# Two-layer cross-attention with an image-prompt branch and residual updates

A Trainium2 kernel in raw Bass, and a series of changes to it. Each change is traced through the code, then its result is given.

The kernel runs 16 batches through two attention layers as 32 batch indices, software-pipelined over steps -4 to 33; each engine works through its own step list, in which an offset says which batch a stage handles. PE forms queries, keys, scores, weighted values and output projections in `ps`, ACT exponentiates and copies, DVE reduces, multiplies and normalises, Pool runs the image-prompt arithmetic, and SP moves data. Queries and keys are stacked as bf16 parts, and four extra rows carry the negated row maxima, so one matmul yields shifted scores. Engines meet through semaphores, most of whose counts are computed from the batch index. `bank_users` plans the shared PSUM banks ahead of time, and `claim_bank` makes PE wait until the bank's previous fill has been consumed.

## The inputs

The reference program's inputs, by name, type and shape:

~~~text
x: float32 [16, 256, 160]
ctx_2048: float32 [16, 64, 256]
fside_S_0: float32 [256]
L0_xattn_W_q: float32 [160, 160]
L0_xattn_W_k: float32 [256, 160]
L0_xattn_W_v: float32 [256, 160]
L0_xattn_W_k_ip: float32 [256, 160]
L0_xattn_W_v_ip: float32 [256, 160]
L0_xattn_W_out: float32 [160, 160]
L0_xattn_b_out: float32 [160]
L1_xattn_Wq: float32 [160, 160]
L1_xattn_Wk: float32 [160, 256]
L1_xattn_Wv: float32 [160, 256]
L1_xattn_Wk_ip: float32 [160, 256]
L1_xattn_Wv_ip: float32 [160, 256]
L1_xattn_Wo: float32 [160, 160]
L1_xattn_bo: float32 [160]
~~~

## The kernel

This version passes the check below. Parts that the changes do not touch are left out, as marked.

~~~python
from contextlib import ExitStack
import numpy as np
import concourse.bass as bass
from concourse import mybir
F32 = mybir.dt.float32
BF16 = mybir.dt.bfloat16
ALU = mybir.AluOpType
ACT = mybir.ActivationFunctionType
AX_X = mybir.AxisListType.X
B, S, C, E, T = 16, 256, 160, 256, 64
H, D = 20, 8
N_IP = 4
PAIRS, R = H // 2, 2 * D
HC = C // 2
HP = PAIRS // 2
ROWS = B * S
NT = (T - N_IP, T)
M2 = (2 * NT[0], 2 * NT[1])
SCALE = float(D) ** -0.5
EPS2 = 1e-24
SEM_SCALE = 0.5
Q_PARTS = (0, 0, 0, 1, 1, 2)
K_PARTS = (0, 1, 2, 0, 1, 0)
KR = 16 * len(Q_PARTS)
KM = KR + 4
V_COLS, NUM0, SUM0, QUAD0, VW_COLS = 16, 16, 24, 26, 32
KE = 2
IP_ROW = 32
Z1 = IP_ROW + H * N_IP
STEPS_UNROLLED = 4
N_G = 2 * B
# ... lines 32 to 56 left out
class At:
    def __init__(self, base, i=None):
        self.base, self.i = base, i
    def n(self, mul=1, add=0):
        v = self.base * mul + add
        return v if self.i is None else self.i * (STEPS_UNROLLED * mul) + v
    def block(self, mul=1, add=0):
        v = self.base // 2 * mul + add
        return v if self.i is None else self.i * (STEPS_UNROLLED // 2 * mul) + v
    def plus(self, k):
        return At(self.base + k, self.i)
    @property
    def layer(self):
        return self.base // B
def need(eng, sem, n):
    if not isinstance(n, int) or n > 0:
        eng.wait_ge(sem, n)
def fixed(eng, v):
    return v if isinstance(v, int) else eng.snap(v)
PE_STEP = [
    [("sc", 1, 0), ("sc", 1, 1), ("sc", 1, 2), ("sc", 1, 3), ("sc", 1, 4), ("mt", 1, 0), ("q", 3, 0), ("vk", 1, 0),
     ("setup", 2, 0), ("keys1", 2, 0)],
    [("st", 0, 0), ("st", 0, 1), ("q", 3, 0), ("ot", -1, 0), ("u", 0, 0), ("st", 0, 2), ("vk", 1, 0),
     ("ot", -1, 1), ("u", 0, 1), ("sc", 1, 0), ("st", 0, 3), ("u", 0, 2), ("sc", 1, 1), ("pv", 0, 0), ("st", 0, 4),
     ("zt", -2, 0), ("vw", -1, 0), ("u", 0, 3), ("sc", 1, 2), ("quad", 0, 0), ("sc", 1, 3), ("u", 0, 4),
     ("sc", 1, 4), ("pv", 0, 1), ("y", -2, 0), ("mt", 1, 0), ("quad", 0, 1), ("pv", 0, 2), ("quad", 0, 2)],
    [("st", 0, 0), ("st", 0, 1), ("sc", 1, 0), ("sc", 1, 1), ("st", 0, 2), ("q", 3, 0), ("sc", 1, 2), ("sc", 1, 3),
     ("ot", -1, 0), ("st", 0, 3), ("ot", -1, 1), ("pv", 0, 0), ("zt", -2, 0), ("sc", 1, 4), ("st", 0, 4),
     ("vk", 1, 0), ("pv", 0, 1), ("mt", 1, 0), ("vw", -1, 0), ("y", -2, 0), ("pv", 0, 2)]]
ACT_STEP = [
    [("mtev", 1, 0), ("kh", 3, 0), ("km", 3, 0), ("qh", 3, 0), ("qm", 3, 0), ("setup", 2, 0), ("iplen", 2, 0),
     ("keys1", 2, 0)],
    [("exp", 0, 0), ("exp", 0, 1), ("ipe", -2, 0), ("qh", 3, 0), ("exp", 0, 2), ("qm", 3, 0), ("exp", 0, 3),
     ("kh", 3, 0), ("exp", 0, 4), ("ztev", -2, 0), ("rsq", -1, 0), ("km", 3, 0), ("mtev", 1, 0), ("otev", 0, 0)],
    [("exp", 0, 0), ("exp", 0, 1), ("ipe", -2, 0), ("exp", 0, 2), ("qh", 3, 0), ("exp", 0, 3), ("qm", 3, 0),
     ("exp", 0, 4), ("ztev", -2, 0), ("kh", 3, 0), ("km", 3, 0), ("mtev", 1, 0), ("rsq", -1, 0), ("otev", 0, 0)]]
DVE_STEP = [
    [("red", 1, 0), ("red", 1, 1), ("red", 1, 2), ("red", 1, 3), ("red", 1, 4), ("neg", 1, 0), ("kr", 3, 0),
     ("kl", 3, 0), ("qr", 3, 0), ("ql", 3, 0), ("kmask", 4, 0), ("vprep", 1, 0)],
    [("ipm", -2, 0), ("on", -1, 0), ("qr", 3, 0), ("w", 0, 0), ("on", -1, 1), ("ipr", -2, 0), ("vprep", 1, 0),
     ("w", 0, 1), ("red", 1, 0), ("ipa", -1, 0), ("w", 0, 2), ("red", 1, 1), ("wz", -1, 0), ("red", 1, 2),
     ("w", 0, 3), ("red", 1, 3), ("w", 0, 4), ("red", 1, 4), ("neg", 1, 0), ("ysb", -2, 0)],
    [("ipm", -2, 0), ("red", 1, 0), ("red", 1, 1), ("ipr", -2, 0), ("qr", 3, 0), ("red", 1, 2), ("red", 1, 3),
     ("on", -1, 0), ("on", -1, 1), ("ipa", -1, 0), ("red", 1, 4), ("neg", 1, 0), ("vprep", 1, 0), ("wz", -1, 0),
     ("ysb", -2, 0)]]
POOL_STEP = [
    [("iplen", 2, 0)],
    [("ipd", -2, 0), ("ipz", -2, 0), ("ql", 3, 0), ("kr", 3, 0), ("ipb", -1, 0), ("vpb", 0, 0), ("kl", 3, 0),
     ("kmask", 4, 0)],
    [("ipd", -2, 0), ("ipz", -2, 0), ("ql", 3, 0), ("kr", 3, 0), ("ipb", -1, 0), ("vpb", 0, 0), ("kl", 3, 0),
     ("kmask", 4, 0)]]
SP_STEP = [
    [("cwd", 2, 0), ("qd", 3, 0), ("mtd", 1, 0), ("kd", 3, 0)],
    [("qd", 3, 0), ("cwd", 2, 0), ("mtd", 1, 0), ("kd", 3, 0), ("outd", -2, 0)],
    [("qd", 3, 0), ("cwd", 2, 0), ("mtd", 1, 0), ("kd", 3, 0), ("outd", -2, 0)]]
FILLS = ("q", "ot", "sc", "vk", "mt", "zt", "vw", "y")
SMALL_FILLS, SMALL0 = ("vk", "vw"), 256
SHARED_BANKS = ((0, 1), (0, 1, 4, 5))
LAYER0_ONLY = ("u", "quad", "vw", "w", "wz", "rsq", "ipe", "ipr", "ipa", "ipb", "ipm", "ipd", "vpb", "ipz")
LAYER1_ONLY = ("outd",)
BY_BLOCK = ("kh", "km", "kmask", "kr", "kl", "kd")
ONCE = ("setup", "iplen", "keys1")
FIRST_STEP, LAST_STEP = -4, N_G + 1
LOOPS = {4: 2, B + 2: 2}
def present(what, g):
    if not 0 <= g < N_G or (what in BY_BLOCK and g % 2) or (what == "qd" and g % 2 == 0) or (what in ONCE and g):
        return False
    return not ((what in LAYER0_ONLY and g >= B) or (what in LAYER1_ONLY and g < B))
def stages_of(steps, t):
    return [(w, d, k) for w, d, k in steps[0 if t < 0 else 1 if t < B else 2] if present(w, t + d)]
def bank_users():
    order, plan, last, turn = [], {}, {}, 0
    for t in range(FIRST_STEP, LAST_STEP + 1):
        banks = SHARED_BANKS[t >= B]
        for w, d, k in stages_of(PE_STEP, t):
            if w in SMALL_FILLS or (w, k) == ("pv", 2):
                bank = 7
            elif w in FILLS:
                bank, turn = banks[turn % len(banks)], turn + 1
            elif w == "u":
                bank = 4 + (t + d + k) % 2
            else:
                continue
            f = (w, t + d, k)
            order.append((t, f))
            plan[f] = bank, last.get(bank)
            last[bank] = f
    return order, plan
def xattn_kernel(nc, xT, ctxT, ctx0, ctx1, side, WQ, WK, WKIP, WV, WVIP, WO0, WREM, WOP, WO1, BO,
                 consts, ones_rows, ident16, outT):
    order, plan = bank_users()
    with ExitStack() as stack:
        def sb(name, shape, dt=F32):
            return stack.enter_context(nc.sbuf_tensor(name, shape, dt))
        def sem(name):
            return stack.enter_context(nc.semaphore(name))
# ... lines 153 to 198 left out
        ps = stack.enter_context(nc.psum_tensor("ps", [128, 8, 512], F32))
# ... lines 200 to 203 left out
        zeroed, vsum, sq_made = sem("zeroed"), sem("vsum"), sem("sq_made")
        setup_ps, setup_sb, inv_step, simw_made = sem("setup_ps"), sem("setup_sb"), sem("inv_step"), sem("simw_made")
        q_ps, q_h, q_r, q_m, q_l = (sem(f"q_{n}") for n in ("ps", "h", "r", "m", "l"))
        k_mask, k_h, k_r, k_m, k_l = (sem(f"k_{n}") for n in ("mask", "h", "r", "m", "l"))
        q_stacked, k_stacked = sem("q_stacked"), sem("k_stacked")
        m_stacked = [sem(f"m_stacked{n}") for n in range(2)]
        cw_in = [sem(f"cw_in{n}") for n in range(2)]
        sc_ps, red_done, m_hi, m_lo, mt_ps, mt_sb = (
            sem(n) for n in ("sc_ps", "red_done", "m_hi", "m_lo", "mt_ps", "mt_sb"))
        st_ps, exp_done, u_ps, w_done, core_done = (sem(n) for n in ("st_ps", "exp_done", "u_ps", "w_done", "core_done"))
        vk_ps, v_made, sim_made, gram_made, simv_made = (
            sem(n) for n in ("vk_ps", "v_made", "sim_made", "gram_made", "simv_made"))
        vpb_made, vw_ps, wz_made = sem("vpb_made"), sem("vw_ps"), sem("wz_made")
        ot_sb, ot_ps, r_made, stat_made, z_made = (sem(n) for n in ("ot_sb", "ot_ps", "r_made", "stat_made", "z_made"))
        ip_least, ip_q2, ip_half, ip_rsq, ip_fused, ip_max, ip_less, ip_exp, ip_sum, ip_rec, ip_z = (
            sem(n) for n in ("ip_least", "ip_q2", "ip_half", "ip_rsq", "ip_fused", "ip_max", "ip_less", "ip_exp", "ip_sum",
                             "ip_rec", "ip_z"))
        pool_chain, act_chain = sem("pool_chain"), sem("act_chain")
        zt_ps, zt_sb, y_ps, y_sb, out_done = (sem(n) for n in ("zt_ps", "zt_sb", "y_ps", "y_sb", "out_done"))
        ident = cst[:, C_ID:C_ID + 128]
        def stats(lo, hi):
            return stat[:, :, :, lo:hi].rearrange("p t a c -> p (t a) c")
        def by_head(ap):
            return ap.rearrange("p (a h) -> p a h", h=2)
        def consumed(f, a):
            what, k = f[0], f[2]
            if what == "pv":
                return ot_sb, a.n(1, 1)
            if what == "u":
                return w_done, a.n(5, k + 1)
            if what == "q":
                return q_r, a.n(1, 1)
            if what == "ot":
                return z_made, a.n(2, k + 1)
            if what == "sc":
                return red_done, a.n(6, 6 if k == 4 else k + 1)
            if what == "vk":
                return (gram_made if a.layer == 0 else v_made), a.n(1, 1)
            return {"mt": mt_sb, "zt": zt_sb, "vw": wz_made, "y": y_sb}[what], a.n(1, 1)
        def bank_of(what, a, k):
            return plan[what, a.base, k][0]
        def claim_bank(pe, what, a, k):
            if a.i is None:
                bank, before = plan[what, a.base, k]
                if before:
                    pe.wait_ge(*consumed(before, At(before[1])))
                return bank
            bank, before = plan[what, a.base + STEPS_UNROLLED, k]
            pe.wait_ge(*consumed(before, At(before[1] - STEPS_UNROLLED, a.i)))
            assert bank == plan[what, a.base, k][0]
            return bank
        def run(steps, stages, before_loop=None):
            def body(t):
                for what, d, k in stages_of(steps, t.base):
                    stages[what](t.plus(d), k)
# ... lines 259 to 272 left out
        def splits(eng, tt):
            def kmask(a, _):
                lay, nt = a.layer, NT[a.layer]
                if a.base == 0:
                    eng.wait_ge(w_in, 32)
                    eng.wait_ge(setup_sb, 4)
                elif a.base == 2:
                    eng.wait_ge(setup_sb, 6)
                elif a.base == B:
                    eng.wait_ge(setup_sb, 12)
                need(eng, k_l, a.block(1, 0))
                bs = bass.ds(a.n(1, -lay * B), 2)
# ... lines 285 to 295 left out
            def flat(ap):
                return ap.rearrange("p a b c -> p (a b c)")
            def kr(a, _):
                eng.wait_ge(k_h, a.block(1, 1))
                tt(flat(krem[:, :, :, :]), flat(kmk[:, :, :, :]), flat(kp[:, 0, :, :, :]), ALU.subtract).then_inc(k_r, 1)
            def kl(a, _):
                eng.wait_ge(k_m, a.block(1, 1))
                tt(flat(kp[:, 2, :, :, :]), flat(krem[:, :, :, :]), flat(kp[:, 1, :, :, :]), ALU.subtract).then_inc(k_l, 1)
            def ql(a, _):
                half = a.base % 2
                eng.wait_ge(q_m, a.n(1, 1))
                tt(qp[:, 2, half, :], qr[:, :], qp[:, 1, half, :], ALU.subtract).then_inc(q_l, 1)
            return {"kmask": kmask, "kr": kr, "kl": kl, "ql": ql}
        block = stack.enter_context(nc.Block())
        @block.sync
        def _(sp):
# ... lines 312 to 315 left out
            for n in range(2):
                for slot in range(2):
                    for b2 in range(2):
                        sp.dma_start(ks[n][KR:KM, slot, :, b2, :],
                                     ones_rows[n].unsqueeze(1).broadcast_to([4, PAIRS, 128])).then_inc(rows_in, 16)
            for n in range(2):
                sp.dma_start(cw[:, n, :, M2[0] + T:], WV[0]).then_inc(rest_in, 16)
# ... lines 323 to 334 left out
            def load_context(a, _):
                n = a.base % 2
                dst, src, first = ((cw[:, n, :, 0:M2[0] + T], ctx0, 0) if a.layer == 0
                                   else (cw1[:, n, :, :], ctx1, B))
                batch = fixed(sp, a.n(1, -first))
                need(sp, vk_ps, a.n(1, -1))
                sp.dma_start(dst, src[bass.ds(batch, 1)].rearrange("o p k t -> (o p) k t")).then_inc(cw_in[n], 16)
            def store(a, _):
                c = fixed(sp, a.n(S, -ROWS))
                sp.wait_ge(y_sb, a.n(1, 1))
                sp.dma_start(outT[:, :, bass.ds(c, S)], x[:, :, bass.ds(c, S)]).then_inc(out_done, 16)
            def stack_keys(a, _):
                sp.wait_ge(k_l, a.block(1, 1))
                slot = a.base // 2 % 2
                for j, part in enumerate(K_PARTS):
                    sp.dma_start(ks[a.layer][16 * j:16 * j + 16, slot, :, :, :], kp[:, part]).then_inc(k_stacked, 16)
            def stack_queries(a, _):
                sp.wait_ge(q_l, a.n(1, 1))
                slot = a.base // 2 % 2
                for j, part in enumerate(Q_PARTS):
                    sp.dma_start(qs[16 * j:16 * j + 16, slot, :, :], qp[:, part]).then_inc(q_stacked, 16)
            def stack_maxima(a, _):
                sp.wait_ge(mt_sb, a.n(1, 1))
                slot, b2 = a.base // 2 % 2, a.base % 2
                sp.dma_start(qs[KR:KM, slot, :, b2 * S:(b2 + 1) * S], mt[:, b2, :]).then_inc(m_stacked[b2], 16)
            run(SP_STEP, {"cwd": load_context, "outd": store, "kd": stack_keys, "qd": stack_queries,
                          "mtd": stack_maxima})(sp)
            sp.wait_ge(out_done, 16 * B)
        @block.tensor
        def _(pe):
            def accumulate(out, pairs_, sem_=None, **kw):
                for n, (l, r) in enumerate(pairs_):
                    last = nc.tensor.matmul(out, l, r, start=(n == 0), stop=(n == len(pairs_) - 1), **kw)
                if sem_ is not None:
                    last.then_inc(sem_, 1)
            def project_keys(layer, n):
                for half in range(2):
                    accumulate(ps[0:HC, 2 + 2 * half + n, :],
                               [(wk[layer][:, e, half * HC:(half + 1) * HC], ca[:, e, n * 512:(n + 1) * 512])
                                for e in range(KE)], setup_ps)
            ipc = ca[:, :, :].rearrange("p k (b t) -> p k b t", t=T)[:, :, :, T - N_IP:]
            def project_prompts(w, bank):
                for half in range(2):
                    accumulate(ps[0:HC, bank, half * 64:(half + 1) * 64],
                               [(w[:, e, half * HC:(half + 1) * HC], ipc[:, e]) for e in range(KE)], setup_ps)
# ... lines 380 to 384 left out
            def setup(a, _):
                project_keys(0, 1)
                pe.wait_ge(kv_in[1], 16)
                project_prompts(wvip, 7)
                pe.wait_ge(w_in, 32)
                pe.wait_ge(sq_made, 1)
                accumulate(ps[0:128, 7, 128:192], [(cst[:, C_ONE:C_ONE + 128], ipsq[:, e, :]) for e in range(KE)],
                           setup_ps)
            def keys1(a, _):
                pe.wait_ge(setup_sb, 8)
                pe.wait_ge(rest_in, 16 * 12)
                for n in range(2):
                    project_keys(1, n)
            def q(a, _):
                half, lay = a.base % 2, a.layer
                if lay == 0:
# ... lines 401 to 405 left out
                    elif a.base == 4:
                        pe.wait_ge(x_in[2], 16)
                else:
                    pe.wait_ge(y_sb, a.block(2, 2 - B))
                bank = claim_bank(pe, "q", a, 0)
                rows = bass.ds(a.block(2 * S, -lay * ROWS), 2 * S)
                accumulate(ps[0:HC, bank, :], [(wq[lay][:, h, half * HC:(half + 1) * HC], x[:, h, rows])
                                               for h in range(2)], q_ps)
            def sc(a, f):
                slot, b2 = a.base // 2 % 2, a.base % 2
                if f == 0:
                    pe.wait_ge(q_stacked, a.block(16 * len(Q_PARTS), 16 * len(Q_PARTS)))
                    pe.wait_ge(k_stacked, a.block(16 * len(K_PARTS), 16 * len(K_PARTS)))
                bank = claim_bank(pe, "sc", a, f)
                units = [(f // 2, 4 * (f % 2) + n) for n in range(4)] if f < 4 else [(n // 2, 8 + n % 2) for n in range(4)]
                for n, (tile, pair) in enumerate(units):
                    c = b2 * S + tile * 128
                    last = nc.tensor.matmul(ps[:, bank, n * 128:(n + 1) * 128], qs[0:KR, slot, pair, c:c + 128],
                                            ks[a.layer][0:KR, slot, pair, b2, :], start=True, stop=True)
                last.then_inc(sc_ps, 1)
            def mt_(a, _):
                pe.wait_ge(m_lo, a.n(1, 1))
                if a.base == 0:
                    pe.wait_ge(rest_in, 16 * 12)
                bank = claim_bank(pe, "mt", a, 0)
                for tile in range(2):
                    last = nc.tensor.matmul(ps[0:4 * PAIRS, bank, tile * 128:(tile + 1) * 128],
                                            mc[:, tile].rearrange("p a b c -> p (a b c)"), id16[:, :], start=True, stop=True)
                last.then_inc(mt_ps, 1)
            def st(a, c):
                slot, b2, m = a.base // 2 % 2, a.base % 2, M2[a.layer]
                if c == 0:
                    pe.wait_ge(m_stacked[b2], a.block(16, 16))
                    if a.base in (0, B):
                        pe.wait_ge(rows_in, 16 * 8)
                if a.base == 0 and c == 0:
                    pe.wait_ge(setup_sb, 12)
                need(pe, exp_done, a.n(5, c - 1))
                for n in range(2):
                    pair = 2 * c + n
                    last = nc.tensor.matmul(ps[0:m, 2 + (a.base + c) % 2, n * S:(n + 1) * S],
                                            ks[a.layer][0:KM, slot, pair, b2, 0:m],
                                            qs[0:KM, slot, pair, b2 * S:(b2 + 1) * S], start=True, stop=True)
                last.then_inc(st_ps, 1)
            def u(a, c):
                if c == 0:
                    pe.wait_ge(gram_made, a.n(1, 1))
                pe.wait_ge(exp_done, a.n(5, c + 1))
                need(pe, w_done, a.n(5, c - 1))
                nc.tensor.matmul(ps[0:M2[0], 4 + (a.base + c) % 2, :], gram[:, a.base % 2, :],
                                 pt[0:M2[0], a.base % 2, 2 * c:2 * c + 2, :].rearrange("p a b -> p (a b)"),
                                 start=True, stop=True).then_inc(u_ps, 1)
            def out_of(pair):
                j, grp = pair % 4, pair // 4
                return ps[32 * j:32 * j + VW_COLS, 6 + grp // 2, (grp % 2) * S:(grp % 2 + 1) * S]
            def group(grp):
                return range(4 * grp, min(4 * grp + 4, PAIRS))
            def pv(a, grp):
                if grp == 0:
                    need(pe, ot_sb, a.n(1, 0))
                    if a.base == 0:
                        pe.wait_ge(setup_sb, 12)
                    pe.wait_ge(v_made if a.layer else simv_made, a.n(1, 1))
                    if a.base in (0, B):
                        pe.wait_ge(vsum, 4)
                pe.wait_ge(exp_done, a.n(5, (2, 4, 5)[grp]))
                if grp == 2:
                    claim_bank(pe, "pv", a, grp)
                m = M2[a.layer]
                for pair in group(grp):
                    last = nc.tensor.matmul(out_of(pair), vb[a.layer][:, a.base % 2, pair, :],
                                            pt[0:m, a.base % 2, pair, :], start=(grp != 1),
                                            stop=(a.layer == 1), skip_group_check=True)
                if grp == 2 and a.layer == 1:
                    last.then_inc(core_done, 1)
            def quad(a, grp):
                pe.wait_ge(w_done, a.n(5, (2, 4, 5)[grp]))
                for pair in group(grp):
                    last = nc.tensor.matmul(out_of(pair), cst[0:M2[0], C_QSEL:C_QSEL + VW_COLS],
                                            wt[:, a.base % 2, pair, :], start=False, stop=True, skip_group_check=True)
                if grp == 2:
                    last.then_inc(core_done, 1)
            def vk(a, _):
                n = a.base % 2
                pe.wait_ge(cw_in[n], a.block(16, 16))
                if a.base in (0, B):
                    pe.wait_ge(rest_in, 16 * 12)
                if a.base == 0:
                    pe.wait_ge(setup_sb, 8)
                bank = claim_bank(pe, "vk", a, 0)
                m = M2[a.layer]
                if a.layer == 0:
                    accumulate(ps[0:m, bank, SMALL0:SMALL0 + T + C], [(cw[:, n, e, 0:m], cw[:, n, e, m:m + T + C])
                                                        for e in range(KE)], vk_ps)
                else:
                    accumulate(ps[0:m, bank, SMALL0:SMALL0 + C], [(cw1[:, n, e, :], wv1[:, e, :]) for e in range(KE)], vk_ps)
            def vw(a, _):
                pe.wait_ge(vpb_made, a.n(1, 1))
                bank = claim_bank(pe, "vw", a, 0)
                accumulate(ps[0:Z1, bank, SMALL0:SMALL0 + C], [(vpb[:, a.base % 2, h, :], wop[:, h, :]) for h in range(2)], vw_ps)
            def ot(a, tile):
                pe.wait_ge(ot_sb, a.n(1, 1))
                bank = claim_bank(pe, "ot", a, tile)
                for grp in range(3):
                    p = 32 * len(group(grp))
                    last = nc.tensor.transpose(ps[:, bank, grp * 128:grp * 128 + p],
                                               ots[0:p, grp, tile * 128:(tile + 1) * 128], cst[0:p, C_ID:C_ID + p])
                last.then_inc(ot_ps, 1)
            def zt_(a, _):
                if a.layer == 0:
                    pe.wait_ge(ip_z, a.n(1, 1))
                pe.wait_ge(z_made, a.n(2, 2))
                bank = claim_bank(pe, "zt", a, 0)
                for tile in range(2):
                    for h, (lo, hi) in enumerate(((0, 128), (128, C + H * N_IP)) if a.layer == 0 else ((0, HC), (HC, C))):
                        last = nc.tensor.transpose(ps[0:hi - lo, bank, h * S + tile * 128:h * S + (tile + 1) * 128],
                                                   z[:, a.base % 2, tile, lo:hi], ident)
                last.then_inc(zt_ps, 1)
            def y(a, _):
                pe.wait_ge(zt_sb, a.n(1, 1))
                if a.layer == 0:
                    pe.wait_ge(wz_made, a.n(1, 1))
                bank = claim_bank(pe, "y", a, 0)
                for mh in range(2):
                    cols = slice(mh * HC, (mh + 1) * HC)
                    if a.layer == 0:
                        ops = [(wo0[:, cols], zt[:, 0, :]), (wz[:, a.base % 2, cols], zt[0:Z1, 1, :])]
                    else:
                        ops = [(wo1[:, h, cols], zt[0:HC, h, :]) for h in range(2)]
                    accumulate(ps[0:HC, bank, mh * S:(mh + 1) * S], ops, y_ps if mh else None)
            def settle(t):
                last = {plan[f][0]: f for step, f in order if step < t}
                for bank in SHARED_BANKS[t >= B] + (7,):
                    pe.wait_ge(*consumed(last[bank], At(last[bank][1])))
# ... lines 540 to 542 left out
        def _(act):
# ... lines 544 to 550 left out
            def keep_keys(layer, n, first):
                for half in range(2):
                    act.wait_ge(setup_ps, first + half)
                    nc.scalar.copy(kt[layer][:, half, 8 * n:8 * n + 8, 0:NT[layer]],
                                   ps[0:HC, 2 + 2 * half + n, :].rearrange("p (b t) -> p b t", t=T)[:, :, 0:NT[layer]]
                                   ).then_inc(setup_sb, 1)
            keep_keys(0, 0, 1)
            act.wait_ge(setup_ps, 4)
            for half in range(2):
                nc.scalar.copy(kt[0][:, half, :, T - N_IP:],
                               ps[0:HC, 6, half * 64:(half + 1) * 64].rearrange("p (b t) -> p b t", t=N_IP)).then_inc(setup_sb, 1)
            def setup(a, _):
                keep_keys(0, 1, 5)
                act.wait_ge(setup_ps, 9)
                nc.scalar.copy(vipt[:, :, :, :].rearrange("p h b t -> p (h b t)"), ps[0:HC, 7, 0:128]).then_inc(setup_sb, 1)
                nc.scalar.copy(inv[:, 0, :], ps[:, 7, 128:192]).then_inc(setup_sb, 1)
            def iplen(a, _):
                act.wait_ge(inv_step, 1)
                nc.scalar.activation(inv[:, 1, :], inv[:, 0, :], ACT.Ln).then_inc(act_chain, 1)
                act.wait_ge(act_chain, 1)
                nc.scalar.activation(inv[:, 1, :], inv[:, 1, :], ACT.Exp, scale=-0.5).then_inc(inv_step, 1)
            def keys1(a, _):
                for n in range(2):
                    keep_keys(1, n, 10 + 2 * n)
            def otev(a, _):
                act.wait_ge(core_done, a.n(1, 1))
                need(act, ot_ps, a.n(2, 0))
                nc.scalar.copy(ots[:, 0:2, :].rearrange("p a b -> p (a b)"), ps[:, 6, :])
                nc.scalar.copy(ots[0:64, 2, :], ps[0:64, 7, 0:S]).then_inc(ot_sb, 1)
            def qh(a, _):
                half = a.base % 2
                act.wait_ge(q_ps, a.n(1, 1))
                need(act, q_stacked, a.block(16 * len(Q_PARTS), 0))
                nc.scalar.copy(qp[:, 0, half, :], ps[0:HC, bank_of("q", a, 0), :]).then_inc(q_h, 1)
            def qm(a, _):
                act.wait_ge(q_r, a.n(1, 1))
                nc.scalar.copy(qp[:, 1, a.base % 2, :], qr[:, :]).then_inc(q_m, 1)
            def kh(a, _):
                act.wait_ge(k_mask, a.block(1, 1))
                need(act, k_stacked, a.block(16 * len(K_PARTS), 0))
                nc.scalar.copy(kp[:, 0, :, :, :].rearrange("p a b c -> p (a b c)"), kmk[:, :, :, :].rearrange("p a b c -> p (a b c)")).then_inc(k_h, 1)
            def km(a, _):
                act.wait_ge(k_r, a.block(1, 1))
                nc.scalar.copy(kp[:, 1, :, :, :].rearrange("p a b c -> p (a b c)"), krem[:, :, :, :].rearrange("p a b c -> p (a b c)")).then_inc(k_m, 1)
            def exp(a, c):
                m = M2[a.layer]
                act.wait_ge(st_ps, a.n(5, c + 1))
                if c == 0:
                    need(act, core_done, a.n(1, -1))
                nc.scalar.activation(pt[0:m, a.base % 2, 2 * c:2 * c + 2, :].rearrange("p a b -> p (a b)"),
                                     ps[0:m, 2 + (a.base + c) % 2, :], ACT.Exp, scale=SCALE).then_inc(exp_done, 1)
            def rsq(a, _):
                act.wait_ge(ip_q2, a.n(1, 1))
                nc.scalar.activation(e40[:, 2, :], e40[:, 1, :], ACT.Ln).then_inc(act_chain, 1)
                act.wait_ge(act_chain, a.n(1, 2))
                nc.scalar.activation(e40[:, 3, :], e40[:, 2, :], ACT.Exp, scale=-0.5).then_inc(ip_rsq, 1)
            def ipe(a, _):
                act.wait_ge(ip_less, a.n(1, 1))
                nc.scalar.activation(e160[:, 2, :, :], e160[:, 1, :, :], ACT.Exp).then_inc(ip_exp, 1)
            def mtev(a, _):
                act.wait_ge(mt_ps, a.n(1, 1))
                need(act, m_stacked[a.base % 2], a.block(16, 0))
                nc.scalar.copy(mt[:, a.base % 2, :], ps[0:4 * PAIRS, bank_of("mt", a, 0), 0:S]).then_inc(mt_sb, 1)
            def ztev(a, _):
                act.wait_ge(zt_ps, a.n(1, 1))
                need(act, y_ps, a.n(1, 0))
                bank = bank_of("zt", a, 0)
                if a.layer == 0:
                    nc.scalar.copy(zt[:, 0, :], ps[:, bank, 0:S])
                    nc.scalar.copy(zt[0:Z1, 1, :], ps[0:Z1, bank, S:2 * S]).then_inc(zt_sb, 1)
                else:
                    nc.scalar.copy(zt[0:HC, :, :], ps[0:HC, bank, :].rearrange("p (a b) -> p a b", a=2)).then_inc(zt_sb, 1)
            run(ACT_STEP, {"otev": otev, "qh": qh, "qm": qm, "kh": kh, "km": km, "exp": exp, "rsq": rsq, "ipe": ipe,
                           "mtev": mtev, "ztev": ztev, "setup": setup, "iplen": iplen, "keys1": keys1})(act)
        @block.vector
        def _(dve):
            for n in range(2):
                nc.vector.memset(vb[n][:, :, :, :], 0.0).then_inc(zeroed, 1)
            nc.vector.memset(vpb[:, :, :, 0:IP_ROW], 0.0).then_inc(zeroed, 1)
            dve.wait_ge(c_in[0], 32)
            dve.wait_ge(c_in[1], 16)
# ... lines 632 to 637 left out
            for n, col in ((0, C_MHH0), (1, C_MHH1)):
                for ring in range(2):
                    nc.vector.tensor_copy(vb[n][:, ring, :, SUM0:SUM0 + 2],
                                          cst[0:M2[n], col:col + 2].unsqueeze(1).broadcast_to([M2[n], PAIRS, 2])).then_inc(vsum, 1)
            def qr_(a, _):
                half = a.base % 2
                dve.wait_ge(q_h, a.n(1, 1))
                need(dve, q_l, a.n(1, 0))
                nc.vector.tensor_tensor(qr[:, :], ps[0:HC, bank_of("q", a, 0), :], qp[:, 0, half, :],
                                        ALU.subtract).then_inc(q_r, 1)
            def w(a, c):
                dve.wait_ge(u_ps, a.n(5, c + 1))
                if c == 0:
                    need(dve, core_done, a.n(1, -1))
                r = a.base % 2
                nc.vector.tensor_tensor(wt[:, r, 2 * c:2 * c + 2, :].rearrange("p a b -> p (a b)"),
                                        ps[0:M2[0], 4 + (a.base + c) % 2, :],
                                        pt[0:M2[0], r, 2 * c:2 * c + 2, :].rearrange("p a b -> p (a b)"),
                                        ALU.mult).then_inc(w_done, 1)
            def on(a, tile):
                dve.wait_ge(ot_ps, a.n(2, tile + 1))
                o = ps[:, bank_of("ot", a, tile), 0:PAIRS * VW_COLS].rearrange("p (a c) -> p a c", c=VW_COLS)
                if tile == 0:
                    need(dve, z_made, a.n(2, 0))
                nc.vector.reciprocal(rs[:, tile, :, :], o[:, :, SUM0:SUM0 + 2]).then_inc(r_made, 1)
                if a.layer == 0:
                    need(dve, ip_fused, a.n(1, 0))
                    nc.vector.tensor_copy(stat[:, tile, :, :], o[:, :, NUM0:NUM0 + 12]).then_inc(stat_made, 1)
                need(dve, zt_ps, a.n(1, -1))
                dve.wait_ge(r_made, a.n(2, tile + 1))
                nc.vector.tensor_tensor(z[:, a.base % 2, tile, 0:C].rearrange("p (a b c) -> p a b c", b=2, c=D),
                                        o[:, :, 0:R].rearrange("p a (b c) -> p a b c", c=D),
                                        rs[:, tile, :, :].unsqueeze(3).broadcast_to([128, PAIRS, 2, D]),
                                        ALU.mult).then_inc(z_made, 1)
            def red(a, f):
                nt = NT[a.layer]
                dve.wait_ge(sc_ps, a.n(5, f + 1))
# ... lines 675 to 677 left out
                for tile, p0, np_, c0 in parts:
# ... lines 679 to 681 left out
                    nc.vector.tensor_reduce(mx[:, tile, p0:p0 + np_, :],
                                            o[:, :, 0:2 * nt].rearrange("p a (h t) -> p a h t", t=nt),
                                            AX_X, ALU.max).then_inc(red_done, 1)
            def neg(a, _):
                dve.wait_ge(red_done, a.n(6, 6))
                need(dve, mt_ps, a.n(1, 0))
                src = mx[:, :, :, :].rearrange("p t a h -> p t h a")
                nc.vector.tensor_scalar(mc[:, :, 0, :, :], src, -1.0, None, ALU.mult).then_inc(m_hi, 1)
                dve.wait_ge(m_hi, a.n(1, 1))
                for tile in range(2):
                    last = nc.vector.scalar_tensor_tensor(mc[:, tile, 1, :, :], src[:, tile], -1.0, mc[:, tile, 0, :, :],
                                                          ALU.mult, ALU.subtract)
                last.then_inc(m_lo, 1)
            def ipa(a, _):
                dve.wait_ge(stat_made, a.n(2, 2))
                need(dve, ip_fused, a.n(1, 0))
                nc.vector.scalar_tensor_tensor(by_head(e40[:, 0, :]), stats(8, 10), EPS2, stats(8, 10),
                                               ALU.mult, ALU.mult).then_inc(ip_least, 1)
                dve.wait_ge(ip_least, a.n(1, 1))
                nc.vector.tensor_tensor(by_head(e40[:, 1, :]), by_head(e40[:, 0, :]), stats(10, 12),
                                        ALU.max).then_inc(ip_q2, 1)
                dve.wait_ge(ip_q2, a.n(1, 1))
                nc.vector.tensor_scalar(e40[:, 0, :], e40[:, 1, :], -0.5, None, ALU.mult).then_inc(ip_half, 1)
            def ipm(a, _):
                dve.wait_ge(ip_fused, a.n(1, 1))
                nc.vector.tensor_reduce(e40[:, 7, :], e160[:, 0, :, :], AX_X, ALU.max).then_inc(ip_max, 1)
            def ipr(a, _):
                dve.wait_ge(ip_exp, a.n(1, 1))
                nc.vector.tensor_reduce(e40[:, 5, :], e160[:, 2, :, :], AX_X, ALU.add).then_inc(ip_sum, 1)
                dve.wait_ge(ip_sum, a.n(1, 1))
                nc.vector.reciprocal(e40[:, 6, :], e40[:, 5, :]).then_inc(ip_rec, 1)
            def vprep(a, _):
                m, r, lay = M2[a.layer], a.base % 2, a.layer
                dve.wait_ge(vk_ps, a.n(1, 1))
# ... lines 716 to 737 left out
            def wz_(a, _):
                dve.wait_ge(vw_ps, a.n(1, 1))
                need(dve, y_ps, a.n(1, -1))
                nc.vector.tensor_tensor(wz[:, a.base % 2, :], ps[0:Z1, bank_of("vw", a, 0), SMALL0:SMALL0 + C], wrem[:, :],
                                        ALU.add).then_inc(wz_made, 1)
            def ysb(a, _):
                dve.wait_ge(y_ps, a.n(1, 1))
                bank = bank_of("y", a, 0)
                rows = bass.ds(a.n(S, -a.layer * ROWS), S)
                for mh in range(2):
                    last = nc.vector.scalar_tensor_tensor(x[:, mh, rows], ps[0:HC, bank, mh * S:(mh + 1) * S],
                                                          bo[:, a.layer, mh:mh + 1], x[:, mh, rows], ALU.add, ALU.add)
                last.then_inc(y_sb, 1)
# ... lines 751 to 753 left out
        def _(pool):
            tt = nc.gpsimd.tensor_tensor
            def iplen(a, _):
                pool.wait_ge(setup_sb, 8)
                nc.gpsimd.tensor_scalar(inv[:, 0, :], inv[:, 0, :], EPS2, None, ALU.max).then_inc(inv_step, 1)
                pool.wait_ge(inv_step, 2)
# ... lines 760 to 773 left out
            def linked(a, per, k, ins):
                ins.then_inc(pool_chain, 1)
                pool.wait_ge(pool_chain, a.n(per, k))
            IPC = 7
            def ipb(a, _):
                pool.wait_ge(ip_half, a.n(1, 1))
                pool.wait_ge(ip_rsq, a.n(1, 1))
# ... lines 781 to 792 left out
                tt(e160[:, 0, :, :], e160[:, 0, :, :], e160[:, 1, :, :], ALU.add).then_inc(ip_fused, 1)
            def ipd(a, _):
                pool.wait_ge(ip_max, a.n(1, 1))
                tt(e160[:, 1, :, :], e160[:, 0, :, :], e40[:, 7, :].unsqueeze(2).broadcast_to([128, 2 * H, N_IP]),
                   ALU.subtract).then_inc(ip_less, 1)
            def ipz(a, _):
                pool.wait_ge(ip_rec, a.n(1, 1))
                if a.base == 0:
# ... lines 801 to 811 left out
            def vpb_(a, _):
                if a.base == 0:
                    pool.wait_ge(zeroed, 3)
                need(pool, vw_ps, a.n(1, -1))
                for half in range(2):
                    last = tt(vpb[:, a.base % 2, half, IP_ROW:].rearrange("p (h n) -> p h n", n=N_IP),
                              vipt[:, half, bass.ds(a.n(), 1), :].broadcast_to([HC, H, N_IP]),
                              cst[0:HC, C_MVH + half * H:C_MVH + (half + 1) * H].unsqueeze(2).broadcast_to([HC, H, N_IP]),
                              ALU.mult)
                last.then_inc(vpb_made, 1)
            run(POOL_STEP, {**splits(pool, tt), "ipb": ipb, "ipd": ipd,
                            "ipz": ipz, "vpb": vpb_, "iplen": iplen})(pool)
def kernel(x, ctx_2048, fside_S_0, L0_xattn_W_q, L0_xattn_W_k, L0_xattn_W_v, L0_xattn_W_k_ip, L0_xattn_W_v_ip,
# ... lines 825 to 828 left out
    def tiles(w, p):
        w = np.asarray(w)
        return w.reshape(-1, p, w.shape[1]).transpose(1, 0, 2)
# ... lines 832 to 862 left out
    for name, a in data.items():
        a = np.ascontiguousarray(a)
        arrays["in_" + name] = a
        args[name] = nc.dram_tensor("in_" + name, a.shape, mybir.dt.from_np(a.dtype), kind="ExternalInput").ap()
    args["outT"] = nc.dram_tensor("out_T", (HC, 2, ROWS), F32, kind="ExternalOutput").ap()
# ... lines 868 to 871 left out
~~~

## The check

Each version is built for the chip and then run in the instruction-level simulator with its race detector on. The run must end, and the outputs must be finite and agree with the reference within bounds. A version can fail by a data race (a PSUM bank conflict among them), a semaphore race, a deadlock, NaN or inf, wrong values, a read of memory that it has not written, or a refusal by the build. The simulator fills memory that was never written with NaN and refuses most reads of bytes that still belong to an earlier tile.

## Change 1, to the kernel above

~~~diff
--- before.py
+++ after.py
@@ -490,8 +490,6 @@
                 pe.wait_ge(cw_in[n], a.block(16, 16))
                 if a.base in (0, B):
                     pe.wait_ge(rest_in, 16 * 12)
-                if a.base == 0:
-                    pe.wait_ge(setup_sb, 8)
                 bank = claim_bank(pe, "vk", a, 0)
                 m = M2[a.layer]
                 if a.layer == 0:
~~~

The change removes from `vk` the wait for `setup_sb` at 8 that PE made before the first batch's fill of bank 7. Two things are to be checked: whether an earlier PE wait, such as the one in `keys1`, already orders that fill behind the same `setup_sb` count, and whether that count covers ACT's copies of bank 7 into `vipt` and `inv`.

`PE_STEP[0]` holds `("keys1", 2, 0)` and `("vk", 1, 0)`. Batch 0 of `keys1` falls at step -2 and batch 0 of `vk` at step -1, on the same queue. `keys1` begins with `pe.wait_ge(setup_sb, 8)`, and its matmuls precede `vk` in program order. The Trainium skill's PSUM page states that MATMULs start and complete in that order. Bank 7 has no earlier planned user, so `claim_bank` adds no wait for batch 0; the wait in `keys1` already orders this fill.

ACT raises `setup_sb` twice in `keep_keys(0, 0, 1)`, twice for the prompt columns of `kt[0]`, twice in `keep_keys(0, 1, 5)`, then once with the copy into `vipt` and once with the copy into `inv`. That is 8, and the last two are the bank 7 reads. The four copies of ACT's `keys1` wait for `setup_ps` at 10 or more, which PE raises only after its own wait for 8, so they cannot stand in for those reads. When `vk` fills columns 256 to 479, both copies have ended.

Verdict: it passes the check.

Result: the version passed the check.

## Change 2, to the kernel above

~~~diff
--- before.py
+++ after.py
@@ -76,10 +76,10 @@
 PE_STEP = [
     [("sc", 1, 0), ("sc", 1, 1), ("sc", 1, 2), ("sc", 1, 3), ("sc", 1, 4), ("mt", 1, 0), ("q", 3, 0), ("vk", 1, 0),
      ("setup", 2, 0), ("keys1", 2, 0)],
-    [("st", 0, 0), ("st", 0, 1), ("q", 3, 0), ("ot", -1, 0), ("u", 0, 0), ("st", 0, 2), ("vk", 1, 0),
-     ("ot", -1, 1), ("u", 0, 1), ("sc", 1, 0), ("st", 0, 3), ("u", 0, 2), ("sc", 1, 1), ("pv", 0, 0), ("st", 0, 4),
-     ("zt", -2, 0), ("vw", -1, 0), ("u", 0, 3), ("sc", 1, 2), ("quad", 0, 0), ("sc", 1, 3), ("u", 0, 4),
-     ("sc", 1, 4), ("pv", 0, 1), ("y", -2, 0), ("mt", 1, 0), ("quad", 0, 1), ("pv", 0, 2), ("quad", 0, 2)],
+    [("st", 0, 0), ("st", 0, 1), ("q", 3, 0), ("ot", -1, 0), ("u", 0, 0), ("st", 0, 2), ("ot", -1, 1), ("u", 0, 1),
+     ("sc", 1, 0), ("st", 0, 3), ("sc", 1, 1), ("u", 0, 2), ("pv", 0, 0), ("st", 0, 4), ("sc", 1, 2),
+     ("zt", -2, 0), ("quad", 0, 0), ("sc", 1, 3), ("u", 0, 3), ("sc", 1, 4), ("u", 0, 4), ("pv", 0, 1),
+     ("mt", 1, 0), ("vw", -1, 0), ("y", -2, 0), ("quad", 0, 1), ("vk", 1, 0), ("pv", 0, 2), ("quad", 0, 2)],
     [("st", 0, 0), ("st", 0, 1), ("sc", 1, 0), ("sc", 1, 1), ("st", 0, 2), ("q", 3, 0), ("sc", 1, 2), ("sc", 1, 3),
      ("ot", -1, 0), ("st", 0, 3), ("ot", -1, 1), ("pv", 0, 0), ("zt", -2, 0), ("sc", 1, 4), ("st", 0, 4),
      ("vk", 1, 0), ("pv", 0, 1), ("mt", 1, 0), ("vw", -1, 0), ("y", -2, 0), ("pv", 0, 2)]]
@@ -87,30 +87,30 @@
     [("mtev", 1, 0), ("kh", 3, 0), ("km", 3, 0), ("qh", 3, 0), ("qm", 3, 0), ("setup", 2, 0), ("iplen", 2, 0),
      ("keys1", 2, 0)],
     [("exp", 0, 0), ("exp", 0, 1), ("ipe", -2, 0), ("qh", 3, 0), ("exp", 0, 2), ("qm", 3, 0), ("exp", 0, 3),
-     ("kh", 3, 0), ("exp", 0, 4), ("ztev", -2, 0), ("rsq", -1, 0), ("km", 3, 0), ("mtev", 1, 0), ("otev", 0, 0)],
-    [("exp", 0, 0), ("exp", 0, 1), ("ipe", -2, 0), ("exp", 0, 2), ("qh", 3, 0), ("exp", 0, 3), ("qm", 3, 0),
-     ("exp", 0, 4), ("ztev", -2, 0), ("kh", 3, 0), ("km", 3, 0), ("mtev", 1, 0), ("rsq", -1, 0), ("otev", 0, 0)]]
+     ("kh", 3, 0), ("rsq", -1, 0), ("exp", 0, 4), ("ztev", -2, 0), ("km", 3, 0), ("mtev", 1, 0), ("otev", 0, 0)],
+    [("exp", 0, 0), ("exp", 0, 1), ("ipe", -2, 0), ("rsq", -1, 0), ("exp", 0, 2), ("qh", 3, 0), ("exp", 0, 3),
+     ("qm", 3, 0), ("exp", 0, 4), ("ztev", -2, 0), ("kh", 3, 0), ("km", 3, 0), ("mtev", 1, 0), ("otev", 0, 0)]]
 DVE_STEP = [
     [("red", 1, 0), ("red", 1, 1), ("red", 1, 2), ("red", 1, 3), ("red", 1, 4), ("neg", 1, 0), ("kr", 3, 0),
      ("kl", 3, 0), ("qr", 3, 0), ("ql", 3, 0), ("kmask", 4, 0), ("vprep", 1, 0)],
-    [("ipm", -2, 0), ("on", -1, 0), ("qr", 3, 0), ("w", 0, 0), ("on", -1, 1), ("ipr", -2, 0), ("vprep", 1, 0),
-     ("w", 0, 1), ("red", 1, 0), ("ipa", -1, 0), ("w", 0, 2), ("red", 1, 1), ("wz", -1, 0), ("red", 1, 2),
-     ("w", 0, 3), ("red", 1, 3), ("w", 0, 4), ("red", 1, 4), ("neg", 1, 0), ("ysb", -2, 0)],
-    [("ipm", -2, 0), ("red", 1, 0), ("red", 1, 1), ("ipr", -2, 0), ("qr", 3, 0), ("red", 1, 2), ("red", 1, 3),
+    [("ipm", -2, 0), ("on", -1, 0), ("qr", 3, 0), ("w", 0, 0), ("on", -1, 1), ("ipr", -2, 0), ("ipa", -1, 0),
+     ("w", 0, 1), ("red", 1, 0), ("red", 1, 1), ("w", 0, 2), ("red", 1, 2), ("red", 1, 3), ("w", 0, 3),
+     ("red", 1, 4), ("neg", 1, 0), ("w", 0, 4), ("ysb", -2, 0), ("wz", -1, 0), ("vprep", 1, 0)],
+    [("ipm", -2, 0), ("red", 1, 0), ("red", 1, 1), ("qr", 3, 0), ("ipr", -2, 0), ("red", 1, 2), ("red", 1, 3),
      ("on", -1, 0), ("on", -1, 1), ("ipa", -1, 0), ("red", 1, 4), ("neg", 1, 0), ("vprep", 1, 0), ("wz", -1, 0),
      ("ysb", -2, 0)]]
 POOL_STEP = [
     [("iplen", 2, 0)],
-    [("ipd", -2, 0), ("ipz", -2, 0), ("ql", 3, 0), ("kr", 3, 0), ("ipb", -1, 0), ("vpb", 0, 0), ("kl", 3, 0),
+    [("ipd", -2, 0), ("ipz", -2, 0), ("ql", 3, 0), ("kr", 3, 0), ("ipb", -1, 0), ("vpb", -1, 0), ("kl", 3, 0),
      ("kmask", 4, 0)],
-    [("ipd", -2, 0), ("ipz", -2, 0), ("ql", 3, 0), ("kr", 3, 0), ("ipb", -1, 0), ("vpb", 0, 0), ("kl", 3, 0),
+    [("ipd", -2, 0), ("ipz", -2, 0), ("ql", 3, 0), ("kr", 3, 0), ("ipb", -1, 0), ("vpb", -1, 0), ("kl", 3, 0),
      ("kmask", 4, 0)]]
 SP_STEP = [
     [("cwd", 2, 0), ("qd", 3, 0), ("mtd", 1, 0), ("kd", 3, 0)],
     [("qd", 3, 0), ("cwd", 2, 0), ("mtd", 1, 0), ("kd", 3, 0), ("outd", -2, 0)],
     [("qd", 3, 0), ("cwd", 2, 0), ("mtd", 1, 0), ("kd", 3, 0), ("outd", -2, 0)]]
 FILLS = ("q", "ot", "sc", "vk", "mt", "zt", "vw", "y")
-SMALL_FILLS, SMALL0 = ("vk", "vw"), 256
+SMALL_FILLS, SMALL0 = ("vk", "vw", "mt"), 256
 SHARED_BANKS = ((0, 1), (0, 1, 4, 5))
 LAYER0_ONLY = ("u", "quad", "vw", "w", "wz", "rsq", "ipe", "ipr", "ipa", "ipb", "ipm", "ipd", "vpb", "ipz")
 LAYER1_ONLY = ("outd",)
@@ -129,7 +129,7 @@
     for t in range(FIRST_STEP, LAST_STEP + 1):
         banks = SHARED_BANKS[t >= B]
         for w, d, k in stages_of(PE_STEP, t):
-            if w in SMALL_FILLS or (w, k) == ("pv", 2):
+            if w in SMALL_FILLS:
                 bank = 7
             elif w in FILLS:
                 bank, turn = banks[turn % len(banks)], turn + 1
@@ -227,8 +227,6 @@
             return ap.rearrange("p (a h) -> p a h", h=2)
         def consumed(f, a):
             what, k = f[0], f[2]
-            if what == "pv":
-                return ot_sb, a.n(1, 1)
             if what == "u":
                 return w_done, a.n(5, k + 1)
             if what == "q":
@@ -429,7 +427,7 @@
                     pe.wait_ge(rest_in, 16 * 12)
                 bank = claim_bank(pe, "mt", a, 0)
                 for tile in range(2):
-                    last = nc.tensor.matmul(ps[0:4 * PAIRS, bank, tile * 128:(tile + 1) * 128],
+                    last = nc.tensor.matmul(ps[0:4 * PAIRS, bank, SMALL0 + tile * 128:SMALL0 + (tile + 1) * 128],
                                             mc[:, tile].rearrange("p a b c -> p (a b c)"), id16[:, :], start=True, stop=True)
                 last.then_inc(mt_ps, 1)
             def st(a, c):
@@ -469,8 +467,6 @@
                     if a.base in (0, B):
                         pe.wait_ge(vsum, 4)
                 pe.wait_ge(exp_done, a.n(5, (2, 4, 5)[grp]))
-                if grp == 2:
-                    claim_bank(pe, "pv", a, grp)
                 m = M2[a.layer]
                 for pair in group(grp):
                     last = nc.tensor.matmul(out_of(pair), vb[a.layer][:, a.base % 2, pair, :],
~~~

The change reorders the step lists of PE, ACT, DVE and Pool, moves `mt` to the upper half of bank 7, and drops the bank claim of `pv`. Two things are to be checked: whether `mtev` reads the columns that `mt_` writes, and whether `rsq`, `qh`, `qr_` and `ipa` can all proceed in the new ACT and DVE orders at step `B`.

`"mt"` now belongs to `SMALL_FILLS`, so its bank is 7, and `mt_` writes columns 256 to 511 there. `mtev` still copies `ps[0:4 * PAIRS, bank_of("mt", a, 0), 0:S]`, columns 0 to 255 of partitions 0 to 39. For batch 0 this is at step -1. Until then `setup` has filled columns 0 to 127 with `project_prompts(wvip, 7)` and 128 to 191 with the `ipsq` sums. `pv` group 2 covers 0 to 255, but first in step 0, after `exp_done` reaches 5, and those `exp` stages stand behind this `mtev` on ACT. Columns 192 to 255 are unwritten when the copy reads them.

At step 16 ACT meets `rsq` for batch 15 before `qh` for batch 19, and `rsq` waits for `ip_q2` at 16, which stands at 15. DVE meets `qr` for batch 19 before `ipa` for batch 15, and `qr_` waits for `q_h` at 20, which stands at 19. Each waits for what is queued behind the other. This second fault is a deadlock, but the read at step -1 comes seventeen steps earlier.

Verdict: it reads memory that it has not written, or goes out of bounds.

Result: the version read memory that it had not written, or went out of bounds.

~~~text
RuntimeError: Attempt to read data for psum tensor ps (id: 1) accessed memory that's partially uninitialized
~~~

## Change 3, on top of change 1

~~~diff
--- before.py
+++ after.py
@@ -101,16 +101,16 @@
      ("ysb", -2, 0)]]
 POOL_STEP = [
     [("iplen", 2, 0)],
-    [("ipd", -2, 0), ("ipz", -2, 0), ("ql", 3, 0), ("kr", 3, 0), ("ipb", -1, 0), ("vpb", 0, 0), ("kl", 3, 0),
+    [("ipd", -2, 0), ("ipz", -2, 0), ("ql", 3, 0), ("kr", 3, 0), ("ipb", -1, 0), ("vpb", -1, 0), ("kl", 3, 0),
      ("kmask", 4, 0)],
-    [("ipd", -2, 0), ("ipz", -2, 0), ("ql", 3, 0), ("kr", 3, 0), ("ipb", -1, 0), ("vpb", 0, 0), ("kl", 3, 0),
+    [("ipd", -2, 0), ("ipz", -2, 0), ("ql", 3, 0), ("kr", 3, 0), ("ipb", -1, 0), ("vpb", -1, 0), ("kl", 3, 0),
      ("kmask", 4, 0)]]
 SP_STEP = [
     [("cwd", 2, 0), ("qd", 3, 0), ("mtd", 1, 0), ("kd", 3, 0)],
     [("qd", 3, 0), ("cwd", 2, 0), ("mtd", 1, 0), ("kd", 3, 0), ("outd", -2, 0)],
     [("qd", 3, 0), ("cwd", 2, 0), ("mtd", 1, 0), ("kd", 3, 0), ("outd", -2, 0)]]
 FILLS = ("q", "ot", "sc", "vk", "mt", "zt", "vw", "y")
-SMALL_FILLS, SMALL0 = ("vk", "vw"), 256
+SMALL_FILLS, SMALL0 = ("vk", "vw", "mt"), 256
 SHARED_BANKS = ((0, 1), (0, 1, 4, 5))
 LAYER0_ONLY = ("u", "quad", "vw", "w", "wz", "rsq", "ipe", "ipr", "ipa", "ipb", "ipm", "ipd", "vpb", "ipz")
 LAYER1_ONLY = ("outd",)
@@ -129,7 +129,7 @@
     for t in range(FIRST_STEP, LAST_STEP + 1):
         banks = SHARED_BANKS[t >= B]
         for w, d, k in stages_of(PE_STEP, t):
-            if w in SMALL_FILLS or (w, k) == ("pv", 2):
+            if w in SMALL_FILLS:
                 bank = 7
             elif w in FILLS:
                 bank, turn = banks[turn % len(banks)], turn + 1
@@ -227,8 +227,6 @@
             return ap.rearrange("p (a h) -> p a h", h=2)
         def consumed(f, a):
             what, k = f[0], f[2]
-            if what == "pv":
-                return ot_sb, a.n(1, 1)
             if what == "u":
                 return w_done, a.n(5, k + 1)
             if what == "q":
@@ -429,7 +427,7 @@
                     pe.wait_ge(rest_in, 16 * 12)
                 bank = claim_bank(pe, "mt", a, 0)
                 for tile in range(2):
-                    last = nc.tensor.matmul(ps[0:4 * PAIRS, bank, tile * 128:(tile + 1) * 128],
+                    last = nc.tensor.matmul(ps[0:4 * PAIRS, bank, SMALL0 + tile * 128:SMALL0 + (tile + 1) * 128],
                                             mc[:, tile].rearrange("p a b c -> p (a b c)"), id16[:, :], start=True, stop=True)
                 last.then_inc(mt_ps, 1)
             def st(a, c):
@@ -469,8 +467,6 @@
                     if a.base in (0, B):
                         pe.wait_ge(vsum, 4)
                 pe.wait_ge(exp_done, a.n(5, (2, 4, 5)[grp]))
-                if grp == 2:
-                    claim_bank(pe, "pv", a, grp)
                 m = M2[a.layer]
                 for pair in group(grp):
                     last = nc.tensor.matmul(out_of(pair), vb[a.layer][:, a.base % 2, pair, :],
@@ -608,7 +604,7 @@
             def mtev(a, _):
                 act.wait_ge(mt_ps, a.n(1, 1))
                 need(act, m_stacked[a.base % 2], a.block(16, 0))
-                nc.scalar.copy(mt[:, a.base % 2, :], ps[0:4 * PAIRS, bank_of("mt", a, 0), 0:S]).then_inc(mt_sb, 1)
+                nc.scalar.copy(mt[:, a.base % 2, :], ps[0:4 * PAIRS, bank_of("mt", a, 0), SMALL0:]).then_inc(mt_sb, 1)
             def ztev(a, _):
                 act.wait_ge(zt_ps, a.n(1, 1))
                 need(act, y_ps, a.n(1, 0))
~~~

The change runs `vpb` one step later, moves `mt` with its reader `mtev` to the upper half of bank 7, and drops the claim of `pv`. Two things are to be checked: whether `pv` group 2 and the small fills can share bank 7 without that claim, and whether Pool reaches `vpb_made` without needing anything PE issues after `vw`.

`pv` and `quad` group 2 write `out_of(8)` and `out_of(9)`: columns 0 to 255 of bank 7, partitions 0 to 31 and 32 to 63. `mt`, `vk` and `vw` use columns from 256. The columns are disjoint, but the Trainium skill's PSUM page says two engines on one bank and 32-partition quadrant collide even at disjoint columns. In step 0 PE issues `mt` for batch 1, then `quad` group 1, `pv` group 2 and `quad` group 2. `mtev` for batch 1 waits only for `mt_ps` at 2 and reads partitions 0 to 39 of bank 7. `pv` waits for `exp_done` at 5 and `quad` for `w_done` at 5; neither count tells PE that this copy has ended. `quad` can write partitions 0 to 31 while ACT reads them.

`vpb_` now stands in the step of its `vw`, behind `ipb`, which waits for `ip_rsq` and `ip_half`. `rsq` follows `exp` 4 and `ztev`; `ipa` follows `w` 1 and `red` 0. Their PE sources `st` 4, `zt`, `u` 1 and `sc` 0 all precede `vw`, so this place holds. The unordered bank 7 accesses are a race.

Verdict: it fails with a data race.

Result: the version failed with a data race.

~~~text
PsumBankConflict: PSUM bank conflict (core 0): Activation READ(ps) and the earlier PE WRITE(ps) both use PSUM bank 7, partitions 0-31, and nothing orders them: the earlier instruction is PE instruction #116 and engine Activation is only synchronized with PE instructions through #109. Two engines may not access one 2048-byte PSUM bank within the same 32-partition quadrant at the same time, reads included and whether or not their bytes overlap (here partitions 0-31 on PE and 0-39 on Activation): the bank is one single-ported RAM per partition and the hardware does not arbitrate. On trn2 the NEFF runs to completion and NRT reports TRAINIUM_NC_ERROR_TYPE_PSUM_COLLISION (NRT_EXEC_COMPLETED_WITH_ERR, code 1004), a colliding read can return corrupted data and a colliding Activation or DVE write is mostly dropped; measured for every pairing of a PE write, an Activation read or write and a DVE read or write in one block, clean across quadrants and across banks. Order the two with a semaphore wait, or put them on different banks. (neuron-cc's scheduler fences such pairs, in a pass concourse does not run; Tile serializes the accesses to each PSUM bank.)
[cut]
~~~

## Change 4, on top of change 1

~~~diff
--- before.py
+++ after.py
@@ -469,8 +469,6 @@
                     if a.base in (0, B):
                         pe.wait_ge(vsum, 4)
                 pe.wait_ge(exp_done, a.n(5, (2, 4, 5)[grp]))
-                if grp == 2:
-                    claim_bank(pe, "pv", a, grp)
                 m = M2[a.layer]
                 for pair in group(grp):
                     last = nc.tensor.matmul(out_of(pair), vb[a.layer][:, a.base % 2, pair, :],
~~~

The change removes the `claim_bank` call that PE made before `pv` group 2 wrote bank 7, leaving `pv` in the bank plan. Two things are to be checked: whether `vprep` and `wz_` read only bank 7 columns that `pv` group 2 leaves alone, and whether every `vk` and `vw` accumulation has ended before a `start=True` matmul of `pv` clears that bank's bits.

`wz_` reads columns 256 to 415 of bank 7 on partitions 0 to 111, and the `vk` fill that `vprep` consumes starts at column 256. `pv` group 2 writes columns 0 to 255 on partitions 0 to 63. The bytes are disjoint.

`vk` and `vw` are each one `accumulate` of two consecutive matmuls, the last with `stop`. PE completes matmuls in order, so no group is open when `pv` clears the bits.

Disjoint columns are not enough: the Trainium skill's PSUM page makes any two engines collide on one bank and quadrant. In layer 0 `mt_` stands between `vw` and `pv` group 2 and waits for `m_lo`, which `neg` raises after `vprep` and `wz`. The third DVE list puts `neg` before both. At step 16 PE issues `vw` for batch 15, `y` for batch 14, then `pv` group 2 for batch 16, which waits only for `exp_done` at 85; `y` needs `wz_made` at 15, not 16. `wz_` for batch 15 passes `vw_ps` at 16 and `y_ps` at 14, then reads partitions 0 to 31 while `pv` writes them.

Verdict: it fails with a data race.

Result: the version failed with a data race.

~~~text
PsumBankConflict: PSUM bank conflict (core 0): DVE READ(ps) and the earlier PE WRITE(ps) both use PSUM bank 7, partitions 0-31, and nothing orders them: the earlier instruction is PE instruction #1325 and engine DVE is only synchronized with PE instructions through #1320. Two engines may not access one 2048-byte PSUM bank within the same 32-partition quadrant at the same time, reads included and whether or not their bytes overlap (here partitions 0-31 on PE and 0-111 on DVE): the bank is one single-ported RAM per partition and the hardware does not arbitrate. On trn2 the NEFF runs to completion and NRT reports TRAINIUM_NC_ERROR_TYPE_PSUM_COLLISION (NRT_EXEC_COMPLETED_WITH_ERR, code 1004), a colliding read can return corrupted data and a colliding Activation or DVE write is mostly dropped; measured for every pairing of a PE write, an Activation read or write and a DVE read or write in one block, clean across quadrants and across banks. Order the two with a semaphore wait, or put them on different banks. (neuron-cc's scheduler fences such pairs, in a pass concourse does not run; Tile serializes the accesses to each PSUM bank.)
[cut]
~~~

## Change 5, to the kernel above

~~~diff
--- before.py
+++ after.py
@@ -101,16 +101,16 @@
      ("ysb", -2, 0)]]
 POOL_STEP = [
     [("iplen", 2, 0)],
-    [("ipd", -2, 0), ("ipz", -2, 0), ("ql", 3, 0), ("kr", 3, 0), ("ipb", -1, 0), ("vpb", 0, 0), ("kl", 3, 0),
+    [("ipd", -2, 0), ("ipz", -2, 0), ("ql", 3, 0), ("kr", 3, 0), ("ipb", -1, 0), ("vpb", -1, 0), ("kl", 3, 0),
      ("kmask", 4, 0)],
-    [("ipd", -2, 0), ("ipz", -2, 0), ("ql", 3, 0), ("kr", 3, 0), ("ipb", -1, 0), ("vpb", 0, 0), ("kl", 3, 0),
+    [("ipd", -2, 0), ("ipz", -2, 0), ("ql", 3, 0), ("kr", 3, 0), ("ipb", -1, 0), ("vpb", -1, 0), ("kl", 3, 0),
      ("kmask", 4, 0)]]
 SP_STEP = [
     [("cwd", 2, 0), ("qd", 3, 0), ("mtd", 1, 0), ("kd", 3, 0)],
     [("qd", 3, 0), ("cwd", 2, 0), ("mtd", 1, 0), ("kd", 3, 0), ("outd", -2, 0)],
     [("qd", 3, 0), ("cwd", 2, 0), ("mtd", 1, 0), ("kd", 3, 0), ("outd", -2, 0)]]
 FILLS = ("q", "ot", "sc", "vk", "mt", "zt", "vw", "y")
-SMALL_FILLS, SMALL0 = ("vk", "vw"), 256
+SMALL_FILLS, SMALL0 = ("vk", "vw", "mt"), 256
 SHARED_BANKS = ((0, 1), (0, 1, 4, 5))
 LAYER0_ONLY = ("u", "quad", "vw", "w", "wz", "rsq", "ipe", "ipr", "ipa", "ipb", "ipm", "ipd", "vpb", "ipz")
 LAYER1_ONLY = ("outd",)
~~~

The change runs `vpb` one step later and assigns `mt` to bank 7, with its columns and the claim of `pv` as they were. Two things are to be checked: whether the claims keep `mt` and `pv` group 2 apart in the columns of bank 7 that both write, and whether `vw` can get `vpb_made` and `mt_sb` without a cycle of waits.

`mt_` writes columns 0 to 255 of bank 7, and `pv` group 2 the same columns. In layer 0 PE issues `vk`, `vw`, `mt`, then `pv` group 2. The claim of `pv` at step t finds `mt` of batch t+1 and waits for `mt_sb` at t+2, after the copy in `mtev`. The next step's `vk` finds `pv` and waits for `ot_sb`, raised by the copy of `ps[0:64, 7, 0:S]`; `mt` comes later on PE. Layer 1 keeps `vk`, `mt`, `pv`; at step 16 `vw` stands between, claiming `mt_sb` at 18, and `pv` claims `wz_made` at 16. The two stay apart. The first `mt` finds no earlier user of bank 7, but PE's `keys1`, one step before, has waited for `setup_sb` at 8, which ACT raises with its last copy out of the `setup` fills there.

In layer 0 `vpb_` waits behind `ipb`, which needs `rsq`, after `exp` 4 and `ztev`, and `ipa`, after `w` 1 and `red` 0. Their sources `st` 4, `zt`, `u` 1 and `sc` 0 precede `vw` on PE. At step 16 `mt` precedes `vw`, and ACT runs `mtev` before `rsq`, so `mt_sb` comes first, then `ip_rsq`, `ipb` and `vpb_made`. No wait in these chains needs something issued after `vw`.

Verdict: it passes the check.

Result: the version passed the check.

## Change 6, to the kernel above

~~~diff
--- before.py
+++ after.py
@@ -429,7 +429,7 @@
                     pe.wait_ge(rest_in, 16 * 12)
                 bank = claim_bank(pe, "mt", a, 0)
                 for tile in range(2):
-                    last = nc.tensor.matmul(ps[0:4 * PAIRS, bank, tile * 128:(tile + 1) * 128],
+                    last = nc.tensor.matmul(ps[0:4 * PAIRS, bank, SMALL0 + tile * 128:SMALL0 + (tile + 1) * 128],
                                             mc[:, tile].rearrange("p a b c -> p (a b c)"), id16[:, :], start=True, stop=True)
                 last.then_inc(mt_ps, 1)
             def st(a, c):
~~~

The change makes `mt_` write its two transposed tiles from column `SMALL0` of its bank instead of from column 0. Two things are to be checked: whether the copy in `mtev` reads the columns of `ps` that `mt_` now fills, and whether `claim_bank` still guarantees that the bank's previous user is finished with the columns from `SMALL0` on.

`mt_` now fills columns 256 to 511 of its bank, while `mtev` copies `ps[0:4 * PAIRS, bank_of("mt", a, 0), 0:S]`, columns 0 to 255. The copy takes what the bank's previous user left. For batch 0 that is `sc` fill 3, raw scores. At step 16, with four banks in turn, `ot` tile 0 of batch 15 is four turns before `mt` of batch 17, so `mtev` copies un-normalised outputs with their denominators in columns `SUM0:SUM0 + 2` of each 32.

The claim waits for `red_done` after an `sc` fill or `z_made` after an `ot` fill. The `sc` fill spans all 512 columns, and `on` reads columns 0 to 319 before raising `z_made`. Columns from 256 on are free when `mt_` writes.

The copied rows go into `qs[KR:KM]`, where the negated maximum kept every exponent near or below 0. In layer 1 sums of exponentials are added there instead, and `exp` with `scale=SCALE` makes new sums that return as offsets two batches later. A sum of 60 already gives e^21, and an offset that size overflows fp32 to inf.

Verdict: it produces NaN or inf.

Result: the version produced NaN or inf.

~~~text
NonfiniteError: dt.float32@ps_set+1536:[[4096, 128], [1, 512]]_acted has 21848 nonfinite elements, 33.33740234375%
~~~
